# A change to a kernel

A Trainium2 kernel in raw Bass. Each change is traced through the code before it is run; then its result is given, and at the end why.

## The inputs

From the reference program:

~~~python
kernel_name = 'mk_metaformer_d2_conv_nchw1024_r4_eab985'
~~~

The reference program's inputs, by name, type and shape:

~~~text
x: float32 [4, 256, 24, 24]
L0_conv_global_token: float32 [1, 1, 64]
L0_conv_in_proj_w: float32 [256, 64]
L0_conv_conv_w: float32 [128, 4]
L0_conv_conv_b: float32 [128]
L0_conv_x_proj_w: float32 [36, 128]
L0_conv_dt_proj_w: float32 [128, 4]
L0_conv_dt_proj_b: float32 [128]
L0_conv_A_log: float32 [128, 16]
L0_conv_D: float32 [128]
L0_conv_out_proj_w: float32 [64, 128]
L0_ffn_router_w: float32 [8, 256]
L0_ffn_w_gate: float32 [8, 256, 512]
L0_ffn_w_up: float32 [8, 256, 512]
L0_ffn_w_down: float32 [8, 512, 256]
L0_ffn_sg: float32 [256, 512]
L0_ffn_su: float32 [256, 512]
L0_ffn_sd: float32 [512, 256]
L1_conv_global_token: float32 [1, 1, 64]
L1_conv_in_proj_w: float32 [256, 64]
L1_conv_conv_w: float32 [128, 4]
L1_conv_conv_b: float32 [128]
L1_conv_x_proj_w: float32 [36, 128]
L1_conv_dt_proj_w: float32 [128, 4]
L1_conv_dt_proj_b: float32 [128]
L1_conv_A_log: float32 [128, 16]
L1_conv_D: float32 [128]
L1_conv_out_proj_w: float32 [64, 128]
L1_ffn_router_w: float32 [8, 256]
L1_ffn_w1: float32 [8, 256, 1024]
L1_ffn_b1: float32 [8, 1024]
L1_ffn_w2: float32 [8, 1024, 256]
L1_ffn_b2: float32 [8, 256]
~~~

## The kernel

This version passes the check below. Parts that the changes do not touch are left out, as marked.

~~~python
from contextlib import ExitStack
import concourse.bass as bass
from concourse import mybir
F32 = mybir.dt.float32
I32 = mybir.dt.int32
U32 = mybir.dt.uint32
ALU = mybir.AluOpType
ACT = mybir.ActivationFunctionType
AX_X = mybir.AxisListType.X
P = 128
B, C, H, W = 4, 256, 24, 24
HW = H * W
TT = 96
ROWS = TT // W
TPB = HW // TT
NT = B * TPB
GT = 3
R = 2
DM, DI, DS, DC, DR = C // 4, 128, 16, 4, 4
LSEQ = HW * R * R + 1
BANK = 512
CPB = 5
NCH = B * CPB
TC = 462
PAD = DC - 1
LPAD = PAD + CPB * TC
CW = TC + PAD
NG, DG = 4, 32
NM, NS = 4, 4
ITEMS = NG * NM
REP_ROWS = 2 * NG + 2 * NM
# ... lines 32 to 47 left out
NE, TOPK = 8, (2, 1)
# ... lines 49 to 55 left out
CAP = -(-3 * B * HW // (2 * NE))
CT = 108
CTILES = CAP // CT
assert CTILES * CT == CAP and RTILES % 2 == 0 and STILES % 2 == 0 and B * HW % P == 0
assert NE * CAP + B * HW <= SLOTS0
assert R * DM == P and NS * DG == P and CPB * TC >= LSEQ and NG * DG == DI and NM * NS == DS and TC <= BANK
def memory(nc, ctx, phase, used):
    def sb(name, shape, dt=F32):
        return ctx.enter_context(nc.sbuf_tensor(f"{phase}_{name}", shape, dt))
    def ps(name, shape, dt=F32):
        return ctx.enter_context(nc.psum_tensor(f"{phase}_{name}", shape, dt))
    def sem(name):
# ... lines 68 to 84 stand in the diff
    NW = 13
    routed = g["xs"][B * HW:SLOTS0, :].rearrange("(n p r) c -> n p (r c)", p=P, r=4)
    def sync(sp):
# ... lines 88 to 113 stand in the diff
        pool.memset(g["sel"][:, :, :], 0.0).then_inc(pool_steps, 1)
        pool.wait_ge(pool_steps, 3)
        pool.affine_select(out=g["ident"][:, :], in_=g["ident"][:, :], compare_op=ALU.not_equal, fill=1.0,
                           base=0, pattern=[[-1, P]], channel_multiplier=1).then_inc(ident_ready, 1)
        for l in range(2):
            pool.memset(g["mamba"][l]["wz"][0:DM, :], 0.0).then_inc(wz_zeroed, 1)
        pool.memset(zero[:, :], 0.0).then_inc(zeroed, 1)
# ... lines 121 to 126 left out
    def tensor(pe, t):
        b, j = divmod(t, TPB)
        if t == 0:
# ... lines 130 to 178 stand in the diff
    def gpsimd_tile(pool, t):
        if t >= NB:
            pool.wait_ge(ready, t - NB + 1)
        for c in range(top):
            if t >= NB:
                pool.wait_ge(fetched[c][t % NB], 16 * (t // NB))
# ... lines 185 to 196 stand in the diff
        for c in range(top):
            last = c == top - 1
            dve.wait_ge(fetched[c][t % NB], times)
            if c:
                dve.wait_ge(part_ready, t + 1)
            dst = T[:, t, :] if last else part[:, t % NB, :]
            ins = nc.vector.scalar_tensor_tensor(out=dst, in0=rows[:, t % NB, c, :], scalar=g["share"][:, c, t:t + 1],
                                                 in1=src, op0=ALU.mult, op1=ALU.add)
            if not last:
                ins.then_inc(part_ready, 1)
                src = part[:, t % NB, :]
            elif not shared:
                ins.then_inc(ready, 1)
        if shared:
            ins.then_inc(summed, 1)
            dve.wait_ge(summed, t + 1)
            dve.wait_ge(s_fetched[t % NB], times)
# ... lines 214 to 329 stand in the diff
        T, m, sel = g["T"], g["mamba"][l], g["sel"]
        xs = sb("xs", [P, CW - 1])
# ... lines 332 to 335 left out
        rep = sb("rep", [P, 2 * REP_ROWS, TC])
        dbu, hc = sb("dbu", [P, 4, TC]), sb("hc", [P, HCD, TC])
        hcp, last = sb("hcp", [P, HCP, TC]), sb("last", [P, NP_, TC])
        carry = sb("carry", [P, ITEMS])
        y = sb("y", [P, (NCH + 1) * TC])
# ... lines 341 to 346 stand in the diff
        front_mm, front_act, front_dve, front_pool = sem("front_mm"), sem("front_act"), sem("front_dve"), sem("front_pool")
# ... lines 348 to 353 left out
        half_ready, vare_ready, rstd_ready = sem("half_ready"), sem("vare_ready"), sem("rstd_ready")
        MM_U, MM_Z, MM_DT, MM_BC, MMS = 1, 2, 3, 4, 4
# ... lines 356 to 361 stand in the diff
                return tile[:, k % UBUFS, :]
            return tile[:, bass.ds(eng.snap(k % UBUFS), 1), :]
        @block.sync
        def _(sp):
            def load_xs(k):
                for s in range(2):
                    src = g["seq"][bass.ds(k, 1), :, s:s + CW - 1].rearrange("o c n -> (o c) n")
# ... lines 369 to 375 left out
            def store_bc(k):
                rows = bc_scratch(k).rearrange("o w n -> (o w) n")
                sp.wait_ge(front_act, START + ACTS * k + A_BC)
                sp.dma_start(rows, bc[:, :]).then_inc(bc_stored, 16)
            def store_dt(k):
                sp.wait_ge(front_pool, START + k + 1)
                for q in range(NG):
                    rows = g["dt_rows"].rearrange("(d w q) n -> q d w n", w=2, q=NG)[q]
                    sp.dma_start(rows, dd[q * DG:(q + 1) * DG, :, :]).then_inc(dt_stored, 16)
            def replicate_bc(k):
                rows, row = bc_scratch(k), rep_row(k)
                sp.wait_ge(bc_stored, 16 * (k + 1))
                for s in range(NS):
                    src = rows.rearrange("o (s w) n -> s (o w n)", s=NS)[s:s + 1]
                    sp.dma_start(rep[s * DG:(s + 1) * DG, bass.ds(row + 2 * NG, 2 * NM), :].rearrange("p w n -> p (w n)"),
                                 src.broadcast_to([DG, 2 * NM * TC])).then_inc(rep_loaded, 16)
            def replicate_dt(k):
                row = rep_row(k)
                src = g["dt_rows"].rearrange("(d w) n -> d (w n)", d=DG)
                sp.wait_ge(dt_stored, 16 * NG * (k + 1))
# ... lines 396 to 412 stand in the diff
                replicas_before = sp.snap(replicas)
                items_before = START + ITEMS * k
# ... lines 415 to 424 left out
                store_bc(k + 2)
# ... lines 426 to 431 stand in the diff
                pe.sem_inc(s, START)
            def prep_u(k):
                pe.wait_ge(xs_loaded, 32 * (k + 1))
                pe.wait_ge(front_dve, START + DVES * k)
                nc.tensor.matmul(front[:, 0, 0:TC], m["wu"][:, 0, :], xs[:, 0:TC], start=True, stop=False)
                nc.tensor.matmul(front[:, 0, 0:TC], m["wu"][:, 1, :], xs[:, 2:2 + TC],
                                 start=False, stop=True).then_inc(front_mm, 1)
            def prep_z(k):
                nc.tensor.matmul(front[:, 1, 0:TC], m["wz"][:, :], xs[:, 2:2 + TC],
                                 start=True, stop=True).then_inc(front_mm, 1)
            def prep_dt(k):
                pe.wait_ge(front_act, START + ACTS * k + A_Z)
                nc.tensor.matmul(front[:, 0, 0:TC], m["wdt"][:, :], chunk_of(pe, u, k),
                                 start=True, stop=True).then_inc(front_mm, 1)
# ... lines 446 to 456 stand in the diff
                pe.wait_ge(y_ready, START + k)
                nc.tensor.matmul(ysum[:, 0:TC], m["diag"][:, :], chunk_of(pe, u, k), start=True, stop=False)
                for at, i in enumerate(SUM_ORDER):
                    end = at == ITEMS - 1
# ... lines 461 to 481 left out
                    mm = nc.tensor.matmul(out[:, q, :], yp[:, b % 2, q, j * TT:(j + 1) * TT], m["wout"][:, :],
                                          start=True, stop=True, skip_group_check=True)
# ... lines 484 to 489 left out
        def _(act):
# ... lines 491 to 499 left out
            def prep_silu(k):
                act.wait_ge(front_mm, START + MMS * k + MM_Z)
                act.wait_ge(y_ready, START + k - UBUFS + 1)
                nc.scalar.activation(out_of(u, k), front[:, 0, 0:TC], ACT.Silu, bias=conv_b).then_inc(front_act, 1)
                nc.scalar.activation(out_of(sz, k), front[:, 1, 0:TC], ACT.Silu).then_inc(front_act, 1)
# ... lines 505 to 511 left out
            def prep_one(k):
                act.wait_ge(front_act, START + ACTS * k + A_EXP)
                nc.scalar.activation(front[:, 0, 0:TC], ex[:, :], ACT.Copy, bias=1.0).then_inc(front_act, 1)
# ... lines 515 to 517 left out
            def prep_bc(k):
                act.wait_ge(front_mm, START + MMS * k + MM_BC)
# ... lines 520 to 531 stand in the diff
                    k = pair * 2 + par
                    act.wait_ge(rep_loaded, 16 * REPS * (k + 1))
                    for i in range(ITEMS):
                        free = i - STATE_GAP[i]
                        before = 0 if free >= 0 else 1
                        free %= ITEMS
# ... lines 538 to 555 left out
            for b in range(B):
# ... lines 557 to 559 left out
                for i in range(R):
                    src, dst = planes(b, i)
                    nc.scalar.activation(dst, src, ACT.Copy).then_inc(unshuffled, 1)
        @block.gpsimd
        def _(pool):
            for s in (dbu_ready, front_pool, hcp_ready):
                pool.sem_inc(s, START)
            at = pool.alloc_register(f"pool_row{l}")
            def prep(k):
                pool.wait_ge(front_dve, START + DVES * k + D_DT)
                if isinstance(k, int):
                    u_k = u[:, k % UBUFS, :]
                else:
# ... lines 573 to 579 stand in the diff
                    first = par * REP_ROWS
                    pool.wait_ge(rep_loaded, 16 * REPS * (k + 1))
                    def read_out(i):
                        n = ON_POOL.index(i)
                        pool.wait_ge(scan_done, START + ITEMS * k + i + 1)
# ... lines 585 to 587 left out
                    for i in range(ITEMS):
                        pool.wait_ge(scan_done, START + ITEMS * k + i - 3)
                        pool.tensor_tensor(dbu[:, i % 4, :], rep[:, first + NG + i // NM, :], rep[:, first + 2 * NG + i % NM, :],
                                           ALU.mult).then_inc(dbu_ready, 1)
                        if i == AT_DTU:
                            prep(k + 1)
                        if i - 3 in ON_POOL:
                            read_out(i - 3)
# ... lines 596 to 603 stand in the diff
                pool.tensor_tensor(g["rstd"][:, own], vare[:, own], mhalf[:, :], ALU.pow).then_inc(rstd_ready, 1)
        @block.vector
        def _(dve):
# ... lines 607 to 609 left out
            def prep_rr(k):
                dve.wait_ge(front_act, START + ACTS * k + A_ONE)
                nc.vector.scalar_tensor_tensor(out=rr[:, :], in0=front[:, 0, 0:TC], scalar=1.0, in1=ex[:, :],
                                               op0=ALU.subtract, op1=ALU.subtract).then_inc(front_dve, 1)
            def prep_dt(k):
                done = START + DVES * k
                dve.wait_ge(front_act, START + ACTS * k + A_LN)
                dve.wait_ge(front_dve, done + D_R)
                nc.vector.tensor_tensor(front[:, 1, 0:TC], front[:, 1, 0:TC], rr[:, :], ALU.subtract).then_inc(front_dve, 1)
                if not (isinstance(k, int) and k == 0):
# ... lines 620 to 628 stand in the diff
                own = y[:, k * TC:(k + 1) * TC] if isinstance(k, int) else y[:, bass.ds(k * TC, TC)]
                nc.vector.tensor_tensor(own, ysum[:, 0:TC], chunk_of(dve, sz, k + UBUFS - 1), ALU.mult).then_inc(y_ready, 1)
            nc.vector.memset(ysum[:, 0:TC], 0.0).then_inc(gate_zeroed, 1)
            nc.vector.memset(sz[:, UBUFS - 1, :], 0.0).then_inc(gate_zeroed, 1)
            dve.wait_ge(gate_zeroed, 2)
            with dve.Fori(0, B) as b:
# ... lines 635 to 691 left out
                    nc.vector.tensor_scalar(vare[:, own], g["mv"][:, own, 1], 1e-5, None, ALU.add).then_inc(vare_ready, 1)
def phase_route(nc, a, g, l, prefetch):
    top = TOPK[l]
    with ExitStack() as ctx:
        sb, ps, sem = memory(nc, ctx, f"route{l}", g["used"])
        T, ident = g["T"], g["ident"]
        mv, rstd = g["mv"], g["rstd"]
# ... lines 699 to 701 left out
        lg, best, which = sb("lg", [TT, NT, NE]), sb("best", [TT, NT, NE]), sb("which", [TT, NT, NE], U32)
# ... lines 703 to 705 left out
        both, picked = sb("both", [TT, NE, NT]), sb("picked", [TT, NE, NT])
        before, ones = sb("before", [TT, TT]), sb("ones", [TT, TT])
# ... lines 708 to 710 left out
        tiles, ends, first = sb("tiles", [TT, NE]), sb("ends", [TT, NE]), sb("first", [TT, NE])
        slotf, kept = sb("slotf", [TT, 2, NT]), sb("kept", [TT, NT])
        token, base = sb("token", [TT, NT]), sb("base", [TT, NT])
        tile_id, passed, owner = sb("tile_id", [1, RTILES, NE]), sb("passed", [1, RTILES, NE]), sb("owner", [1, RTILES])
        dif, ee, den, prob = sb("dif", [TT, NT, NE]), sb("ee", [TT, NT, NE]), sb("den", [TT, NT]), sb("prob", [TT, NT])
        tp, lgp = ps("tp", [P, 2, BANK]), ps("lgp", [TT, B, BANK])
        rank_ps, tot_ps = ps("rank", [TT, BANK]), ps("tot_ps", [TT, BANK])
        top_steps = sem("top_steps")
        xn_ready, turned, xT_ready, scored = sem("xn_ready"), sem("turned"), sem("xT_ready"), sem("scored")
        consts, wr_loaded, one_ready, counted = sem("consts"), sem("wr_loaded"), sem("one_ready"), sem("counted")
        steps, exp_asked, exp_ready, slots_ready = sem("steps"), sem("exp_asked"), sem("exp_ready"), sem("slots_ready")
        straight = sem("straight")
        block = ctx.enter_context(nc.Block())
        @block.sync
        def _(sp):
            sp.dma_start(wr[:, :, :], a[f"L{l}_wrT"].rearrange("(k p) e -> p k e", p=P)).then_inc(wr_loaded, 16)
            prefetch(sp)
            if l == 0:
                for t in range(NT):
                    sp.wait_ge(xn_ready, t + 1)
                    sp.dma_start(g["xs"][t * TT:(t + 1) * TT, :], xn[:, t, :]).then_inc(straight, 16)
                sp.wait_ge(straight, 16 * NT)
# ... lines 733 to 772 left out
        def _(act):
            for t in range(NT):
                act.wait_ge(turned, t + 1)
                if t >= 2:
                    act.wait_ge(scored, t - 1)
                nc.scalar.activation(xT[:, t % 2, :], tp[:, t % 2, 0:2 * TT], ACT.Copy).then_inc(xT_ready, 1)
            act.wait_ge(exp_asked, 1)
            if l == 0:
                nc.scalar.activation(ee[:, :, 0], dif[:, :, 0], ACT.Exp).then_inc(exp_ready, 1)
            else:
                nc.scalar.activation(ee[:, :, :], dif[:, :, :], ACT.Exp).then_inc(exp_ready, 1)
# ... lines 784 to 872 left out
    sb, ps, sem = memory(nc, ctx, "weights0", g["used"])
# ... lines 874 to 877 left out
        for which, src in ((0, w_g), (1, w_u)):
# ... lines 879 to 890 left out
        sb, ps, sem = memory(nc, ctx, "experts0", g["used"])
        ident, wgu, wd = g["ident"], w["gu"], w["d"]
        xs, xT = sb("xs", [P, 2, C]), sb("xT", [P, 2, C])
        sg, h, hT, eo = sb("sg", [P, 2, F0]), sb("h", [P, 2, F0]), sb("hT", [P, 2, F0]), sb("eo", [P, 2, C])
        tp, gate, up = ps("tp", [P, BANK]), ps("gate", [P, 2, BANK]), ps("up", [P, 2, BANK])
        htp, down = ps("htp", [P, BANK]), ps("down", [P, 2, BANK])
        sent = sem("sent")
        x_loaded, stored = [sem("x_loaded0"), sem("x_loaded1")], [sem("stored0"), sem("stored1")]
        turned, xT_ready, gate_done, up_done = sem("turned"), sem("xT_ready"), sem("gate_done"), sem("up_done")
        sg_ready, h_ready, h_turned, hT_ready = sem("sg_ready"), sem("h_ready"), sem("h_turned"), sem("hT_ready")
        down_done, eo_ready = sem("down_done"), sem("eo_ready")
        block = ctx.enter_context(nc.Block())
# ... lines 903 to 906 left out
        def _(pool):
            scatter(nc, pool, g, TOPK[0], sent)
# ... lines 909 to 1048 left out
        def _(dve):
            dve.sem_inc(h_ready, START)
            with dve.Fori(0, TILES // 2) as i:
                for off in range(2):
                    n, par, _ = tile(i, off)
                    dve.wait_ge(sg_ready, n + 1)
                    dve.wait_ge(up_done, n + 1)
                    dve.wait_ge(h_turned, START + n - 1)
                    nc.vector.tensor_tensor(h[:, par, :], sg[:, par, :], up[:, par, :], ALU.mult).then_inc(h_ready, 1)
def weights1(nc, a, g, ctx):
    sb, ps, sem = memory(nc, ctx, "weights1", g["used"])
# ... lines 1060 to 1076 left out
        sb, ps, sem = memory(nc, ctx, "experts1", g["used"])
        ident = g["ident"]
        w1, w2, b1, b2, w_loaded, bias_loaded = (w[n] for n in ("1", "2", "b1", "b2", "loaded", "bias_loaded"))
        xs, xT = sb("xs", [CT, 2, CTILES, C]), sb("xT", [P, 2, 2, CAP])
        hT, eo = sb("hT", [P, FC1, CAP]), sb("eo", [CT, 2, CTILES, C])
        tp, hid, down = ps("tp", [P, 2, BANK]), ps("hid", [P, 2, BANK]), ps("down", [P, 2, BANK])
        sent = sem("sent")
        x_loaded, stored = ([sem(f"{n}{i}") for i in range(2)] for n in ("x_loaded", "stored"))
        turned, xT_ready, hid_done, hT_ready = sem("turned"), sem("xT_ready"), sem("hid_done"), sem("hT_ready")
        down_done, eo_ready = sem("down_done"), sem("eo_ready")
        block = ctx.enter_context(nc.Block())
# ... lines 1088 to 1142 left out
        def _(act):
            act.sem_inc(hT_ready, START)
            act.wait_ge(bias_loaded, 32)
            def body(e, par, m, last):
                act.wait_ge(down_done, START + CTILES * e)
                for f in range(FC1):
                    bias = b1[:, e, f:f + 1] if isinstance(e, int) else b1[:, bass.ds(e, 1), f:f + 1]
                    act.wait_ge(hid_done, FC1 * e + f + 1)
                    nc.scalar.activation(hT[:, f, :], hid[:, f % 2, 0:CAP], ACT.Gelu,
                                         bias=bias).then_inc(hT_ready, 1)
            every(act, body)
# ... lines 1154 to 1174 left out
        def _(pool):
            def body(e, par, m, last):
                rows = e * CAP if isinstance(e, int) else pool.snap(e * CAP)
                pool.wait_ge(eo_ready, START + CTILES * (e + 1))
                pool.dma_start(g["eo"][bass.ds(rows, CAP), :].rearrange("(i p) c -> p i c", p=CT),
                               eo[:, par, :, :]).then_inc(stored[par], 16)
            scatter(nc, pool, g, TOPK[1], sent)
            every(pool, body)
            for par in range(2):
                pool.wait_ge(stored[par], 16 * (NE // 2))
def phase_output(nc, a, g):
    with ExitStack() as ctx:
        sb, ps, sem = memory(nc, ctx, "output", g["used"])
        yc = sb("yc", [P, B * 2, HW])
        tp = ps("tp", [P, 4, BANK])
        turned, copied, stored = sem("turned"), sem("copied"), sem("stored")
        tiles = combined_tiles(nc, a, g, ctx, 1)
        block = ctx.enter_context(nc.Block())
        @block.gpsimd
        def _(pool):
            for t in range(NT):
                tiles["gpsimd_tile"](pool, t)
        @block.vector
        def _(dve):
            for t in range(NT):
                tiles["vector"](dve, t)
        @block.tensor
        def _(pe):
            for t in range(NT):
                pe.wait_ge(tiles["ready"], t + 1)
                if t >= 4:
                    pe.wait_ge(copied, t - 3)
                for k in range(2):
                    mm = nc.tensor.transpose(tp[:, t % 4, k * TT:(k + 1) * TT], g["T"][:, t, k * P:(k + 1) * P],
                                             g["ident"][0:TT, 0:TT])
                mm.then_inc(turned, 1)
        @block.scalar
        def _(act):
            for t in range(NT):
                b, j = divmod(t, TPB)
                act.wait_ge(turned, t + 1)
                nc.scalar.activation(yc[:, 2 * b:2 * b + 2, j * TT:(j + 1) * TT],
                                     tp[:, t % 4, 0:2 * TT].rearrange("p (k n) -> p k n", k=2), ACT.Copy).then_inc(copied, 1)
        @block.sync
        def _(sp):
            for b in range(B):
                sp.wait_ge(copied, TPB * (b + 1))
                sp.dma_start(a["out"][b].rearrange("(k p) h w -> p k (h w)", p=P),
                             yc[:, 2 * b:2 * b + 2, :]).then_inc(stored, 16)
            sp.wait_ge(stored, 16 * B)
def build(nc, a):
    with ExitStack() as ctx:
        sb, ps, sem = memory(nc, ctx, "all", [])
        g = {"used": [], "T": sb("T", [TT, NT, C]), "ident": sb("ident", [P, P]), "fold": sb("fold", [P, DG]),
             "sel": sb("sel", [P, NG, P]), "mamba": []}
        for l in range(2):
            g["mamba"].append({n: sb(f"m{l}_{n}", s) for n, s in (
                ("wu", [P, 2, DI]), ("wz", [P, DI]), ("wdt", [P, DI]), ("wbc", [P, 2 * DS]),
                ("wout", [P, DM]), ("vec", [P, 3]), ("diag", [P, DI]), ("acol", [P, ITEMS]))})
        g["seq"] = nc.dram_tensor("seq_scratch", (NCH + 3, DM, CW), F32, kind="Internal").ap()
        g["dt_rows"] = nc.dram_tensor("dt_rows", (2 * P, TC), F32, kind="Internal").ap()
        g["bc_rows"] = nc.dram_tensor("bc_rows", (2, 2 * DS, TC), F32, kind="Internal").ap()
        g["xs"] = nc.dram_tensor("slot_rows", (SLOTS0, C), F32, kind="Internal").ap()
        g["eo"] = nc.dram_tensor("expert_rows", (SLOTS0, C), F32, kind="Internal").ap()
        g["slot"] = sb("slot", [TT, 2, NT], I32)
        g["share"] = sb("share", [TT, 2, NT])
# ... lines 1241 to 1247 stand in the diff
                g["xn"] = ffn.enter_context(nc.sbuf_tensor(f"xn{l}", [TT, NT, C], F32))
                w, prefetch = weights(nc, a, g, ffn)
                phase_route(nc, a, g, l, prefetch)
                phase_experts(nc, a, g, w)
            if l == 0:
                nc.clear_and_free_semaphores(g["used"])
# ... lines 1254 to 1289 left out
~~~

## The check

Each version is built for the chip and then run in the instruction-level simulator with its race detector on. The run must end, and the outputs must be finite and agree with the reference within bounds. A version can fail by a data race, a semaphore race, a deadlock, NaN or inf, wrong values, a read of memory that it has not written, or a refusal by the build. The simulator fills memory that was never written with NaN and refuses most reads of bytes that still belong to an earlier tile. The race detector takes semaphore waits and drains, with what follows from them, as order. Queue order serves between TensorE's matmuls and transposes, except in the row-tile case below; on another engine it does not order a compute instruction's write after an earlier compute instruction's read, whatever the distance. It also counts as data races, when nothing orders them, two engines on one PSUM bank and 32-partition quadrant, reads included; two matmuls from different row tiles of one tiling mode into one bank and quadrant; and two Pool instructions in which different Q7 cores both read or both write the same 16 partitions, the cores being counted from each operand's start partition. A wait on an engine's compute instruction covers its earlier compute instructions. Most reads of SBUF or PSUM bytes last written under another tensor's name are refused, padding included.

## Change 1, to the kernel above

~~~diff
--- before.py
+++ after.py
@@ -68,17 +68,19 @@
         used.append(nc.alloc_semaphore(f"{phase}_{name}"))
         return used[-1]
     return sb, ps, sem
-def x_tiles(nc, a, g, ctx):
+def x_tiles(nc, a, g, ctx, room, tp, wp):
     sb, ps, sem = memory(nc, ctx, "setup", g["used"])
-    xc = sb("xc", [P, B * 2, HW])
-    raw = [{n: sb(f"raw{l}_{n}", s) for n, s in (
-        ("winT", [P, DI]), ("cw", [P, 2, DI]), ("alog", [P, ITEMS]),
-        ("wxT", [DR, DI]), ("wdtT", [DR, DI]))} for l in range(2)]
+    xc = room[:, 0:2 * B * HW].rearrange("p (k n) -> p k n", k=2 * B)
+    raw, at = [], 2 * B * HW
+    for l in range(2):
+        raw.append({"winT": room[:, at:at + DI],
+                    "cw": room[:, at + DI:at + 3 * DI].rearrange("p (k n) -> p k n", k=2),
+                    "wxT": room[0:DR, at + 3 * DI:at + 4 * DI], "wdtT": room[0:DR, at + 4 * DI:at + 5 * DI],
+                    "alog": room[:, at + 5 * DI:at + 5 * DI + ITEMS]})
+        at += 5 * DI + ITEMS
     zero = sb("zero", [P, 4 * C])
-    tp = ps("tp", [P, 4, BANK])
-    wp = ps("wp", [P, BANK])
     ready, zeroed, zero_stored = sem("t_copied"), sem("zeroed"), sem("zero_stored")
-    x_loaded, w_loaded = [sem(f"x_loaded{b}") for b in range(B)], sem("w_loaded")
+    x_loaded, w_loaded = [sem(f"x_loaded{b}") for b in range(B)], [sem(f"w_loaded{l}") for l in range(2)]
     ident_ready, x_turned = sem("ident_ready"), sem("x_turned")
     fold_multiplied, pool_steps, exp_ready, act_copied = sem("fold_multiplied"), sem("pool_steps"), sem("exp_ready"), sem("act_copied")
     wz_zeroed, sel_ready, vec_steps = sem("wz_zeroed"), sem("sel_ready"), sem("vec_steps")
@@ -88,26 +90,30 @@
         for b in range(B):
             sp.dma_start(xc[:, 2 * b:2 * b + 2, :],
                          a["x"][b].rearrange("(k p) h w -> p k (h w)", p=P)).then_inc(x_loaded[b], 16)
+    def sync_weights(sp, l):
         sp.wait_ge(wz_zeroed, 2)
-        for l in range(2):
-            w, m = raw[l], g["mamba"][l]
-            for s in range(2):
-                sp.dma_start(w["winT"][s * DM:(s + 1) * DM, :], a[f"L{l}_winT"][:, 0:DI]).then_inc(w_loaded, 16)
-                for pair in range(2):
-                    tap = a[f"L{l}_cwT"][2 * pair + s:2 * pair + s + 1, :].broadcast_to([DM, DI])
-                    sp.dma_start(w["cw"][s * DM:(s + 1) * DM, pair, :], tap).then_inc(w_loaded, 16)
-            sp.dma_start(m["wz"][DM:P, :], a[f"L{l}_winT"][:, DI:2 * DI]).then_inc(w_loaded, 16)
-            sp.dma_start(w["alog"][:, :], a[f"L{l}_alog"]).then_inc(w_loaded, 16)
-            sp.dma_start(w["wxT"][:, :], a[f"L{l}_xpw"][0:DR, :]).then_inc(w_loaded, 16)
-            sp.dma_start(w["wdtT"][:, :], a[f"L{l}_dtwT"]).then_inc(w_loaded, 16)
-            sp.dma_start(m["wbc"][:, :], a[f"L{l}_bcT"]).then_inc(w_loaded, 16)
-            sp.dma_start(m["wout"][:, :], a[f"L{l}_woT"]).then_inc(w_loaded, 16)
-            sp.dma_start(m["vec"][:, :], a[f"L{l}_vec"]).then_inc(w_loaded, 16)
-        sp.wait_ge(zeroed, 1)
+        w, m = raw[l], g["mamba"][l]
+        for s in range(2):
+            sp.dma_start(w["winT"][s * DM:(s + 1) * DM, :], a[f"L{l}_winT"][:, 0:DI]).then_inc(w_loaded[l], 16)
+            for pair in range(2):
+                tap = a[f"L{l}_cwT"][2 * pair + s:2 * pair + s + 1, :].broadcast_to([DM, DI])
+                sp.dma_start(w["cw"][s * DM:(s + 1) * DM, pair, :], tap).then_inc(w_loaded[l], 16)
+        sp.dma_start(m["wz"][DM:P, :], a[f"L{l}_winT"][:, DI:2 * DI]).then_inc(w_loaded[l], 16)
+        sp.dma_start(w["alog"], a[f"L{l}_alog"]).then_inc(w_loaded[l], 16)
+        sp.dma_start(w["wxT"], a[f"L{l}_xpw"][0:DR, :]).then_inc(w_loaded[l], 16)
+        sp.dma_start(w["wdtT"], a[f"L{l}_dtwT"]).then_inc(w_loaded[l], 16)
+        sp.dma_start(m["wbc"][:, :], a[f"L{l}_bcT"]).then_inc(w_loaded[l], 16)
+        sp.dma_start(m["wout"][:, :], a[f"L{l}_woT"]).then_inc(w_loaded[l], 16)
+        sp.dma_start(m["vec"][:, :], a[f"L{l}_vec"]).then_inc(w_loaded[l], 16)
+    def sync_zero(sp):
         for n in range(routed.shape[0]):
             sp.dma_start(routed[n], zero[:, :]).then_inc(zero_stored, 16)
-    def sync_end(sp):
         sp.wait_ge(zero_stored, 16 * routed.shape[0])
+    def room_free(sp):
+        sp.wait_ge(x_turned, NT)
+        sp.wait_ge(fold_multiplied, 2)
+        sp.wait_ge(exp_ready, 2)
+        sp.wait_ge(vec_steps, 8)
     def gpsimd(pool):
         pool.memset(g["ident"][:, :], 0.0).then_inc(pool_steps, 1)
         pool.memset(g["fold"][:, :], 0.0).then_inc(pool_steps, 1)
@@ -130,49 +136,53 @@
             pe.wait_ge(ident_ready, 1)
         if j == 0:
             pe.wait_ge(x_loaded[b], 16)
-        if t >= 4:
-            pe.wait_ge(ready, t - 3)
+        if t >= 3:
+            pe.wait_ge(ready, t - 2)
         for k in range(2):
-            mm = nc.tensor.transpose(tp[0:TT, t % 4, k * P:(k + 1) * P],
+            mm = nc.tensor.transpose(tp[0:TT, t % 3, k * P:(k + 1) * P],
                                      xc[:, 2 * b + k, j * TT:(j + 1) * TT], g["ident"][:, :])
         mm.then_inc(x_turned, 1)
-    def tensor_end(pe):
-        pe.wait_ge(w_loaded, 16 * 2 * NW)
-        for l in range(2):
-            if l == 1:
-                pe.wait_ge(act_copied, 1)
-            nc.tensor.matmul(wp[:, 0:DI], raw[l]["wxT"][:, :], raw[l]["wdtT"][:, :],
-                             start=True, stop=True).then_inc(fold_multiplied, 1)
-    def scalar_end(act):
-        act.wait_ge(w_loaded, 16 * 2 * NW)
-        for l in range(2):
-            nc.scalar.activation(g["mamba"][l]["acol"][:, :], raw[l]["alog"][:, :], ACT.Exp).then_inc(exp_ready, 1)
-            act.wait_ge(fold_multiplied, l + 1)
-            nc.scalar.activation(g["mamba"][l]["wdt"][:, :], wp[:, 0:DI], ACT.Copy).then_inc(act_copied, 1)
-    def scalar(act, t):
-        act.wait_ge(x_turned, t + 1)
-        nc.scalar.activation(g["T"][:, t, :], tp[0:TT, t % 4, 0:C], ACT.Copy).then_inc(ready, 1)
-    def vector_end(dve):
-        dve.wait_ge(w_loaded, 16 * 2 * NW)
-        for l in range(2):
-            m = g["mamba"][l]
-            nc.vector.tensor_scalar(m["diag"][:, :], g["ident"][:, :], m["vec"][:, 2:3], None, ALU.mult).then_inc(vec_steps, 1)
-            for pair in range(2):
-                nc.vector.tensor_tensor(m["wu"][:, pair, :], raw[l]["winT"][:, :], raw[l]["cw"][:, pair, :],
-                                        ALU.mult).then_inc(vec_steps, 1)
-            dve.wait_ge(exp_ready, l + 1)
-            nc.vector.tensor_scalar(m["acol"][:, :], m["acol"][:, :], -1.0, None, ALU.mult).then_inc(vec_steps, 1)
+    def tensor_weights(pe, l):
+        pe.wait_ge(w_loaded[l], 16 * NW)
+        if l == 1:
+            pe.wait_ge(act_copied, 1)
+        nc.tensor.matmul(wp[:, 0:DI], raw[l]["wxT"], raw[l]["wdtT"],
+                         start=True, stop=True).then_inc(fold_multiplied, 1)
+    def scalar_weights(act, l):
+        act.wait_ge(w_loaded[l], 16 * NW)
+        nc.scalar.activation(g["mamba"][l]["acol"][:, :], raw[l]["alog"], ACT.Exp).then_inc(exp_ready, 1)
+        act.wait_ge(fold_multiplied, l + 1)
+        nc.scalar.activation(g["mamba"][l]["wdt"][:, :], wp[:, 0:DI], ACT.Copy).then_inc(act_copied, 1)
+    def vector(dve, t):
+        dve.wait_ge(x_turned, t + 1)
+        nc.vector.tensor_copy(g["T"][:, t, :], tp[0:TT, t % 3, 0:C]).then_inc(ready, 1)
+    def vector_weights(dve, l):
+        dve.wait_ge(w_loaded[l], 16 * NW)
+        m = g["mamba"][l]
+        nc.vector.tensor_scalar(m["diag"][:, :], g["ident"][:, :], m["vec"][:, 2:3], None, ALU.mult).then_inc(vec_steps, 1)
+        for pair in range(2):
+            nc.vector.tensor_tensor(m["wu"][:, pair, :], raw[l]["winT"], raw[l]["cw"][:, pair, :],
+                                    ALU.mult).then_inc(vec_steps, 1)
+        dve.wait_ge(exp_ready, l + 1)
+        nc.vector.tensor_scalar(m["acol"][:, :], m["acol"][:, :], -1.0, None, ALU.mult).then_inc(vec_steps, 1)
     def nothing(*_):
         pass
-    return {"ready": ready, "sync": sync, "sync_end": sync_end, "gpsimd": gpsimd, "gpsimd_tile": nothing, "tensor": tensor,
-            "tensor_end": tensor_end, "scalar": scalar, "scalar_end": scalar_end, "vector": nothing, "vector_end": vector_end}
-def combined_tiles(nc, a, g, ctx, l):
+    return {"ready": ready, "sync": sync, "sync_weights": sync_weights, "sync_zero": sync_zero, "room_free": room_free,
+            "gpsimd": gpsimd, "gpsimd_tile": nothing, "tensor": tensor, "tensor_weights": tensor_weights, "scalar": nothing,
+            "scalar_weights": scalar_weights, "vector": vector, "vector_weights": vector_weights,
+            "zero": zero, "zeroed": zeroed, "act_copied": act_copied, "vec_steps": vec_steps}
+def combined_tiles(nc, a, g, ctx, l, room=None):
     top, shared = TOPK[l], l == 0
     NB = 4
     sb, ps, sem = memory(nc, ctx, f"combine{l}", g["used"])
     T = g["T"]
-    rows, srow = sb("rows", [TT, NB, top, C]), sb("srow", [TT, NB, C])
-    part = sb("part", [TT, NB, C])
+    if room is None:
+        rows, part = sb("rows", [TT, NB, top, C]), sb("part", [TT, NB, C])
+    else:
+        at = NB * top * C
+        rows = room[0:TT, 0:at].rearrange("p (n k c) -> p n k c", n=NB, k=top)
+        srow = room[0:TT, at:at + NB * C].rearrange("p (n c) -> p n c", n=NB)
+        part = room[0:TT, at + NB * C:at + 2 * NB * C].rearrange("p (n c) -> p n c", n=NB)
     fetched = [[sem(f"fetched{c}_{i}") for i in range(NB)] for c in range(top)]
     s_fetched = [sem(f"s_fetched{i}") for i in range(NB)]
     ready, part_ready, summed = sem("ready"), sem("part_ready"), sem("summed")
@@ -185,12 +195,16 @@
             at = g["slot"][:, c if shared else 1, t:t + 1]
             pool.indirect_dma_start(out=rows[:, t % NB, c, :], out_offset=None, in_=g["eo"][:, :],
                                     in_offset=bass.IndirectOffsetOnAxis(ap=at, axis=0)).then_inc(fetched[c][t % NB], 16)
-    def sync(sp):
-        if shared:
-            for t in range(NT):
-                if t >= NB:
-                    sp.wait_ge(ready, t - NB + 1)
-                sp.dma_start(srow[:, t % NB, :], g["eo"][t * TT:(t + 1) * TT, :]).then_inc(s_fetched[t % NB], 16)
+    def scalar(act, t):
+        first = range(NB) if t == 0 else range(t + NB - 1, t + NB)
+        for n in first:
+            if n >= NT:
+                continue
+            if n >= NB:
+                act.wait_ge(ready, n - NB + 1)
+            act.dma_start(srow[:, n % NB, :], g["eo"][n * TT:(n + 1) * TT, :]).then_inc(s_fetched[n % NB], 16)
+    def room_free(sp):
+        sp.wait_ge(ready, NT)
     def vector(dve, t):
         times = 16 * (t // NB + 1)
         src = T[:, t, :]
@@ -214,116 +228,8 @@
             nc.vector.tensor_tensor(T[:, t, :], T[:, t, :], srow[:, t % NB, :], ALU.add).then_inc(ready, 1)
     def nothing(*_):
         pass
-    return {"ready": ready, "sync": sync, "sync_end": nothing, "gpsimd": nothing, "gpsimd_tile": gpsimd_tile, "tensor": nothing,
-            "tensor_end": nothing, "scalar": nothing, "scalar_end": nothing, "vector": vector, "vector_end": nothing}
-def phase_sequence(nc, a, g, l):
-    with ExitStack() as ctx:
-        sb, ps, sem = memory(nc, ctx, f"seq{l}", g["used"])
-        T = g["T"]
-        tiles = x_tiles(nc, a, g, ctx) if l == 0 else combined_tiles(nc, a, g, ctx, 0)
-        ready = tiles["ready"]
-        stats, mv = sb("stats", [TT, NT, 6]), sb("mv", [TT, NT, 2])
-        vare, rstd, mhalf = sb("vare", [TT, NT]), sb("rstd", [TT, NT]), sb("mhalf", [TT, GT])
-        tn = sb("tn", [TT, 2 * GT, R * R, DM])
-        sq = sb("sq", [DM, B + 1, LPAD])
-        token = sb("token", [DM, 1])
-        tp = ps("tp", [P, 2, BANK])
-        stat_steps, vare_ready, half_ready, rstd_ready = sem("stat_steps"), sem("vare_ready"), sem("half_ready"), sem("rstd_ready")
-        tn_ready, turned, placed = sem("tn_ready"), sem("turned"), sem("placed")
-        padded, token_loaded, stored = sem("padded"), sem("token_loaded"), sem("stored")
-        LAG = 2 * GT - 1
-        block = ctx.enter_context(nc.Block())
-        @block.gpsimd
-        def _(pool):
-            tiles["gpsimd"](pool)
-            pool.memset(mhalf[:, :], -0.5).then_inc(half_ready, 1)
-            pool.memset(sq[:, 0:B, 0:PAD], 0.0).then_inc(padded, 1)
-            pool.memset(sq[:, 0:B, PAD + LSEQ:LPAD], 0.0).then_inc(padded, 1)
-            pool.memset(sq[:, B, 0:CW], 0.0).then_inc(padded, 1)
-            pool.wait_ge(token_loaded, 16)
-            pool.tensor_copy(sq[:, 0:B, PAD:PAD + 1], token[:, :].unsqueeze(1).broadcast_to([DM, B, 1])).then_inc(padded, 1)
-            pool.wait_ge(half_ready, 1)
-            def power(k):
-                own = slice(k * GT, (k + 1) * GT)
-                pool.wait_ge(vare_ready, k + 1)
-                pool.tensor_tensor(rstd[:, own], vare[:, own], mhalf[:, :], ALU.pow).then_inc(rstd_ready, 1)
-            for t in range(NT):
-                tiles["gpsimd_tile"](pool, t)
-                if t > GT and t % GT == 1:
-                    power(t // GT - 1)
-            power(NT // GT - 1)
-        @block.vector
-        def _(dve):
-            def statistics(t):
-                dve.wait_ge(ready, t + 1)
-                nc.vector.bn_stats(stats[:, t, :], T[:, t, :]).then_inc(stat_steps, 1)
-            def normalise(k):
-                dve.wait_ge(rstd_ready, k + 1)
-                for t in range(k * GT, (k + 1) * GT):
-                    if t >= 2 * GT:
-                        dve.wait_ge(turned, t - 2 * GT + 1)
-                    nc.vector.tensor_scalar(tn[:, t % (2 * GT), :, :], T[:, t, :].rearrange("p (c q) -> p q c", q=R * R), mv[:, t, 0:1], rstd[:, t:t + 1],
-                                            ALU.subtract, ALU.mult).then_inc(tn_ready, 1)
-            for k in range(NT // GT):
-                first, end = k * GT, (k + 1) * GT
-                for t in range(first, end):
-                    tiles["vector"](dve, t)
-                    if t > first:
-                        statistics(t - 1)
-                statistics(end - 1)
-                dve.wait_ge(stat_steps, end + first)
-                for t in range(first, end):
-                    nc.vector.bn_aggr(mv[:, t, :], stats[:, t, :]).then_inc(stat_steps, 1)
-                dve.wait_ge(stat_steps, 2 * end)
-                nc.vector.tensor_scalar(vare[:, first:end], mv[:, first:end, 1], 1e-6, None, ALU.add).then_inc(vare_ready, 1)
-                if k >= 1:
-                    normalise(k - 1)
-            normalise(NT // GT - 1)
-            tiles["vector_end"](dve)
-        @block.tensor
-        def _(pe):
-            for s in range(NT + LAG):
-                if s < NT:
-                    tiles["tensor"](pe, s)
-                t = s - LAG
-                if t >= 0:
-                    pe.wait_ge(tn_ready, t + 1)
-                    if t >= 2:
-                        pe.wait_ge(placed, 2 * (t - 1))
-                    for i in range(R):
-                        both = tn[:, t % (2 * GT), R * i:R * i + R, :].rearrange("p q c -> p (q c)")
-                        mm = nc.tensor.transpose(tp[:, t % 2, i * TT:(i + 1) * TT], both, g["ident"][0:TT, 0:TT])
-                    mm.then_inc(turned, 1)
-            tiles["tensor_end"](pe)
-        @block.scalar
-        def _(act):
-            for s in range(NT + LAG):
-                if s < NT:
-                    tiles["scalar"](act, s)
-                t = s - LAG
-                if t < 0:
-                    continue
-                b, j = divmod(t, TPB)
-                act.wait_ge(turned, t + 1)
-                at = PAD + 1 + j * TT * R * R
-                dst = sq[:, b, at:at + TT * R * R].rearrange("c (h i w q) -> c q i h w", h=ROWS, i=R, w=W, q=R)
-                for q in range(R):
-                    src = tp[q * DM:(q + 1) * DM, t % 2, 0:TT * R].rearrange("c (i h w) -> c i h w", i=R, h=ROWS)
-                    nc.scalar.activation(dst[:, q], src, ACT.Copy).then_inc(placed, 1)
-            tiles["scalar_end"](act)
-        @block.sync
-        def _(sp):
-            sp.dma_start(token[:, :], a[f"L{l}_token"]).then_inc(token_loaded, 16)
-            tiles["sync"](sp)
-            sp.wait_ge(padded, 4)
-            for k in range(NCH, NCH + 3):
-                sp.dma_start(g["seq"][k], sq[:, B, 0:CW]).then_inc(stored, 16)
-            for b in range(B):
-                sp.wait_ge(placed, 2 * TPB * (b + 1))
-                for c in range(CPB):
-                    sp.dma_start(g["seq"][CPB * b + c], sq[:, b, c * TC:c * TC + CW]).then_inc(stored, 16)
-            sp.wait_ge(stored, 16 * (NCH + 3))
-            tiles["sync_end"](sp)
+    return {"ready": ready, "gpsimd": nothing, "gpsimd_tile": gpsimd_tile, "tensor": nothing, "scalar": scalar,
+            "vector": vector, "room_free": room_free}
 def phase_mamba(nc, a, g, l):
     with ExitStack() as ctx:
         sb, ps, sem = memory(nc, ctx, f"mamba{l}", g["used"])
@@ -341,6 +247,11 @@
         yp = rep[:, REP_ROWS:2 * REP_ROWS, :].rearrange("p r n -> p (r n)")[:, 0:2 * R * R * HW].rearrange(
             "p (b q n) -> p b q n", b=2, q=R * R)
         stats, vare, mhalf = sb("stats", [TT, NT, 6]), sb("vare", [TT, NT]), sb("mhalf", [TT, GT])
+        smv, srstd = sb("smv", [TT, NT, 2]), sb("srstd", [TT, NT])
+        tn = sb("tn", [TT, 2 * GT, R * R, DM])
+        token = sb("token", [DM, 1])
+        room = rep[:, REP_ROWS:2 * REP_ROWS, :].rearrange("p r n -> p (r n)")
+        sq = y[0:DM, 0:B * LPAD].rearrange("c (b n) -> c b n", b=B)
         state = ps("state", [P, BANKS, BANK])
         ysum, front = ps("ysum", [P, BANK]), ps("front", [P, 2, BANK])
         xs_loaded, rep_loaded, bc_stored, dt_stored = sem("xs_loaded"), sem("rep_loaded"), sem("bc_stored"), sem("dt_stored")
@@ -356,6 +267,16 @@
         A_U, A_Z, A_ABS, A_RELU, A_EXP, A_ONE, A_BC, A_LN, ACTS = 1, 2, 3, 4, 5, 6, 7, 8, 8
         D_R, D_LR, D_DT, DVES = 1, 2, 3, 3
         REPS = 2 * NS
+        turn = state[:, 0:2, :]
+        tiles = x_tiles(nc, a, g, ctx, room, state[:, 2:5, :], ysum) if l == 0 else combined_tiles(nc, a, g, ctx, 0, room)
+        ready = tiles["ready"]
+        sstat_steps, svare_ready, srstd_ready = sem("sstat_steps"), sem("svare_ready"), sem("srstd_ready")
+        tn_ready, turned, placed = sem("tn_ready"), sem("turned"), sem("placed")
+        padded, token_loaded = sem("padded"), sem("token_loaded")
+        seq_stored, seq_rest = [sem(f"seq_stored{k}") for k in range(3)], sem("seq_rest")
+        LAG = 2 * GT - 1
+        RESTS = NCH - 3 + (3 if l == 0 else 0)
+        AT_W, AT_U0, AT_DT0, AT_U1, AT_DT1, AT_RR0, AT_DTU0 = ((7, 11, 14, 18, 20, 5, 19), (99, 10, 10, 14, 14, 4, 17))[l]
         block = ctx.enter_context(nc.Block())
         def chunk_of(eng, tile, k):
             if isinstance(k, int):
@@ -396,17 +317,48 @@
                 for s in range(NS):
                     sp.dma_start(rep[s * DG:(s + 1) * DG, bass.ds(row, 2 * NG), :].rearrange("p w n -> p (w n)"),
                                  src).then_inc(rep_loaded, 16)
+            def store_seq(b, c):
+                k = b * CPB + c
+                sp.wait_ge(placed, 2 * (b * TPB + min(c + 2, TPB)))
+                sp.dma_start(g["seq"][k], sq[:, b, c * TC:c * TC + CW]).then_inc(seq_stored[k] if k < 3 else seq_rest, 16)
+            sp.dma_start(token[:, :], a[f"L{l}_token"]).then_inc(token_loaded, 16)
+            if l == 0:
+                tiles["sync"](sp)
+                tiles["sync_weights"](sp, 0)
+                sp.wait_ge(tiles["zeroed"], 1)
+                for k in range(NCH, NCH + 3):
+                    sp.dma_start(g["seq"][k], tiles["zero"][0:DM, 0:CW]).then_inc(seq_rest, 16)
             replicas = sp.alloc_register(f"replicas{l}")
+            sp.wait_ge(padded, 3)
+            store_seq(0, 0)
+            sp.wait_ge(seq_stored[0], 16)
             load_xs(0)
+            store_seq(0, 1)
+            store_seq(0, 2)
+            sp.wait_ge(seq_stored[1], 16)
             sp.wait_ge(front_mm, START + MM_Z)
             load_xs(1)
+            if l == 0:
+                tiles["sync_weights"](sp, 1)
+            for c in range(3, CPB):
+                store_seq(0, c)
             store_bc(0)
             replicate_bc(0)
+            for c in range(CPB - 2):
+                store_seq(1, c)
             store_dt(0)
+            for c in range(CPB - 2, CPB):
+                store_seq(1, c)
             replicate_dt(0)
+            sp.wait_ge(seq_stored[2], 16)
             sp.wait_ge(front_mm, START + MMS + MM_Z)
             load_xs(2)
             store_bc(1)
+            for b in range(2, B):
+                for c in range(CPB):
+                    store_seq(b, c)
+            sp.wait_ge(seq_rest, 16 * RESTS)
+            tiles["room_free"](sp)
             with sp.Fori(0, NCH) as k:
                 sp.reg_mul(replicas, k, 16 * REPS)
                 sp.reg_add(replicas, replicas, 16 * REPS)
@@ -426,6 +378,8 @@
             sp.wait_ge(rep_loaded, 16 * REPS * (NCH + 1))
             sp.wait_ge(bc_stored, 16 * (NCH + 2))
             sp.wait_ge(xs_loaded, 32 * (NCH + 3))
+            if l == 0:
+                tiles["sync_zero"](sp)
         @block.tensor
         def _(pe):
             for s in (front_mm, hc_summed, hcp_summed, projected):
@@ -446,11 +400,36 @@
             def prep_bc(k):
                 nc.tensor.matmul(front[0:2 * DS, 1, 0:TC], m["wbc"][:, :], chunk_of(pe, u, k),
                                  start=True, stop=True).then_inc(front_mm, 1)
-            for k in range(2):
-                prep_u(k)
-                prep_z(k)
-                prep_dt(k)
-                prep_bc(k)
+            for s in range(NT + LAG):
+                if s < NT:
+                    tiles["tensor"](pe, s)
+                if s == AT_W:
+                    tiles["tensor_weights"](pe, 0)
+                t = s - LAG
+                if t >= 0:
+                    pe.wait_ge(tn_ready, t + 1)
+                    if t >= 2:
+                        pe.wait_ge(placed, 2 * (t - 1))
+                    for i in range(R):
+                        both = tn[:, t % (2 * GT), R * i:R * i + R, :].rearrange("p q c -> p (q c)")
+                        mm = nc.tensor.transpose(turn[:, t % 2, i * TT:(i + 1) * TT], both, g["ident"][0:TT, 0:TT])
+                    mm.then_inc(turned, 1)
+                if s == AT_U0:
+                    if l == 0:
+                        pe.wait_ge(tiles["vec_steps"], 4)
+                    prep_u(0)
+                    prep_z(0)
+                if s == AT_DT0:
+                    prep_dt(0)
+                    prep_bc(0)
+                if s == AT_U1:
+                    prep_u(1)
+                    prep_z(1)
+                if s == AT_DT1:
+                    prep_dt(1)
+                    prep_bc(1)
+            if l == 0:
+                tiles["tensor_weights"](pe, 1)
             with pe.Fori(0, NCH) as k:
                 prep_u(k + 2)
                 prep_z(k + 2)
@@ -520,12 +499,36 @@
                 if not (isinstance(k, int) and k == 0):
                     act.wait_ge(bc_stored, 16 * k)
                 nc.scalar.activation(bc[:, :], front[0:2 * DS, 1, 0:TC], ACT.Copy).then_inc(front_act, 1)
-            for k in range(2):
-                prep_silu(k)
+            def prep_rest(k):
                 prep_exp(k)
                 prep_one(k)
                 prep_bc(k)
                 prep_ln(k)
+            for s in range(NT + LAG):
+                if s < NT:
+                    tiles["scalar"](act, s)
+                if s == AT_W:
+                    tiles["scalar_weights"](act, 0)
+                t = s - LAG
+                if t >= 0:
+                    b, j = divmod(t, TPB)
+                    act.wait_ge(turned, t + 1)
+                    to = PAD + 1 + j * TT * R * R
+                    dst = sq[:, b, to:to + TT * R * R].rearrange("c (h i w q) -> c q i h w", h=ROWS, i=R, w=W, q=R)
+                    for q in range(R):
+                        src = turn[q * DM:(q + 1) * DM, t % 2, 0:TT * R].rearrange("c (i h w) -> c i h w", i=R, h=ROWS)
+                        nc.scalar.activation(dst[:, q], src, ACT.Copy).then_inc(placed, 1)
+                if s == AT_U0:
+                    prep_silu(0)
+                if s == AT_DT0:
+                    prep_rest(0)
+                if s == AT_U1:
+                    prep_silu(1)
+                if s == AT_DT1:
+                    prep_rest(1)
+            if l == 0:
+                tiles["scalar_weights"](act, 1)
+            act.wait_ge(placed, 2 * NT)
             nc.scalar.preload_act_table_set("exp_and_others")
             with act.Fori(0, NCH // 2) as pair:
                 for par in range(2):
@@ -573,7 +576,24 @@
                     pool.reg_add(at, pool.snap(k % UBUFS), 0)
                     u_k = u[:, bass.ds(pool.snap(at), 1), :]
                 pool.tensor_tensor(dd[:, 1, :], dd[:, 0, :], u_k, ALU.mult).then_inc(front_pool, 1)
-            prep(0)
+            tiles["gpsimd"](pool)
+            pool.memset(mhalf[:, :], -0.5).then_inc(half_ready, 1)
+            pool.memset(sq[:, :, 0:PAD], 0.0).then_inc(padded, 1)
+            pool.memset(sq[:, :, PAD + LSEQ:LPAD], 0.0).then_inc(padded, 1)
+            pool.wait_ge(token_loaded, 16)
+            pool.tensor_copy(sq[:, :, PAD:PAD + 1], token[:, :].unsqueeze(1).broadcast_to([DM, B, 1])).then_inc(padded, 1)
+            pool.wait_ge(half_ready, 1)
+            def power(k):
+                own = slice(k * GT, (k + 1) * GT)
+                pool.wait_ge(svare_ready, k + 1)
+                pool.tensor_tensor(srstd[:, own], vare[:, own], mhalf[:, :], ALU.pow).then_inc(srstd_ready, 1)
+            for t in range(NT):
+                tiles["gpsimd_tile"](pool, t)
+                if t > GT and t % GT == 1:
+                    power(t // GT - 1)
+                if t == AT_DTU0:
+                    prep(0)
+            power(NT // GT - 1)
             with pool.Fori(0, NCH // 2) as pair:
                 for par in range(2):
                     k = pair * 2 + par
@@ -596,8 +616,6 @@
                     for i in ON_POOL:
                         if i + 3 >= ITEMS:
                             read_out(i)
-            pool.memset(mhalf[:, :], -0.5).then_inc(half_ready, 1)
-            pool.wait_ge(half_ready, 1)
             for k in range(NT // GT):
                 own = slice(k * GT, (k + 1) * GT)
                 pool.wait_ge(vare_ready, k + 1)
@@ -620,9 +638,44 @@
                     dve.wait_ge(dt_stored, 16 * NG * k)
                 dve.wait_ge(front_dve, done + D_LR)
                 nc.vector.tensor_tensor(dd[:, 0, :], front[:, 1, 0:TC], rx[:, :], ALU.add).then_inc(front_dve, 1)
-            for k in range(2):
-                prep_rr(k)
-                prep_dt(k)
+            def statistics(t):
+                dve.wait_ge(ready, t + 1)
+                nc.vector.bn_stats(stats[:, t, :], T[:, t, :]).then_inc(sstat_steps, 1)
+            def normalise(k):
+                dve.wait_ge(srstd_ready, k + 1)
+                for t in range(k * GT, (k + 1) * GT):
+                    if t >= 2 * GT:
+                        dve.wait_ge(turned, t - 2 * GT + 1)
+                    nc.vector.tensor_scalar(tn[:, t % (2 * GT), :, :], T[:, t, :].rearrange("p (c q) -> p q c", q=R * R), smv[:, t, 0:1], srstd[:, t:t + 1],
+                                            ALU.subtract, ALU.mult).then_inc(tn_ready, 1)
+            for k in range(NT // GT):
+                first, end = k * GT, (k + 1) * GT
+                for t in range(first, end):
+                    tiles["vector"](dve, t)
+                    if t > first:
+                        statistics(t - 1)
+                statistics(end - 1)
+                dve.wait_ge(sstat_steps, end + first)
+                for t in range(first, end):
+                    nc.vector.bn_aggr(smv[:, t, :], stats[:, t, :]).then_inc(sstat_steps, 1)
+                dve.wait_ge(sstat_steps, 2 * end)
+                nc.vector.tensor_scalar(vare[:, first:end], smv[:, first:end, 1], 1e-6, None, ALU.add).then_inc(svare_ready, 1)
+                if k == AT_RR0:
+                    prep_rr(0)
+                    prep_dt(0)
+                if k >= 1:
+                    normalise(k - 1)
+                if l == 0 and k == 2:
+                    tiles["vector_weights"](dve, 0)
+            normalise(NT // GT - 1)
+            prep_rr(1)
+            prep_dt(1)
+            if l == 0:
+                tiles["vector_weights"](dve, 1)
+                dve.wait_ge(tiles["act_copied"], 2)
+            for k in range(3):
+                dve.wait_ge(seq_stored[k], 16)
+            dve.wait_ge(seq_rest, 16 * RESTS)
             def gate(k):
                 dve.wait_ge(hc_summed, START + ND * k)
                 dve.wait_ge(hcp_summed, START + NP_ * k)
@@ -1241,7 +1294,6 @@
         g["mv"], g["rstd"] = sb("mv", [TT, NT, 2]), sb("rstd", [TT, NT])
         g["owner"] = sb("owner", [1, STILES + RTILES], I32)
         for l in range(2):
-            phase_sequence(nc, a, g, l)
             phase_mamba(nc, a, g, l)
             with ExitStack() as ffn:
                 weights, phase_experts = ((weights0, phase_experts0), (weights1, phase_experts1))[l]
~~~

### Trace

1. The hunks, in order.
 - `x_tiles`: `xc` and the raw weights become views of `room`, `tp` becomes three banks passed in, `wp` is passed in, and `w_loaded` is split per layer.
 - Its sync, tensor, scalar and vector ends become per-layer functions. The T copy moves from ScalarE to VectorE. `room_free` is new.
 - `combined_tiles`: `rows`, `srow` and `part` may be views of `room`; the `srow` DMAs move to the ACT queue.
 - `phase_sequence` is removed.
 - `phase_mamba`: adds `smv`, `srstd`, `tn` and `token`, the views `room` (second half of `rep`) and `sq` (in `y`), and `turn` and `tp` inside `state`, with `wp` = `ysum`.
 - The five queues gain the sequence loop, with chunks 0 and 1 prepared at steps AT_*.

2. Do the views fit? `rep`'s half is 16*462 = 7392 floats. `xc` takes 8*576 = 4608 and the raw weights 2*(640+16) = 1312, so 5920. Combine takes 2048+1024+1024 = 4096. `sq` is 4*2313 = 9252 against `y`'s 21*462 = 9702. All are views of one named tensor, so no foreign bytes are read. `state[:, 2:5]` needs five banks; BANKS is left out, though 5 with `ysum` and `front` makes eight.

3. Space: `tn` adds 6144 bytes, `zero` 4096 at l=0, the others about 300. HCD, HCP and other buffers are left out, so the total cannot be formed.

4. Counts. The 13 DMAs per layer are winT 2, cw 4, then wz, alog, wxT, wdtT, wbc, wout and vec, matching `NW`. `seq_rest` gets k = 3..19 (17) and three zero rows at l=0, equal to RESTS, and is awaited only in full. `vec_steps` is 4 per layer, so PE's 4 and the room's 8 are right.

5. Does `store_seq` send columns before they are placed? Tile j fills 4+384j up to 4+384(j+1). Chunk c ends at 462(c+1)+3: 465, 927, 1389, 1851, 2313. These need 2, 3, 4, 5 and 6 tiles, exactly `min(c + 2, TPB)`. Pads and token are covered by `sp.wait_ge(padded, 3)`. The l=1 zero chunks remain in DRAM from l=0.

6. Who overwrites `sq`? `gate` writes `y`, but VectorE first waits all three `seq_stored` and `seq_rest`, which follow SP's waits on `padded` and `placed`. Who overwrites `room`? `replicate_*(1)` inside the SP loop, after `room_free`. At l=0 this covers PE's reads of `xc`, the fold, the exponentials and VectorE's products; at l=1 `ready` NT covers VectorE's reads. Chunk 0's replicas go to the first half.

7. PSUM. `tp` slot t%3 waits `ready >= t-2`, so tile t-3 is copied. `turn` slot t%2 waits `placed >= 2(t-1)`, so tile t-2 is placed. ScalarE's loop writes to `state` follow `act.wait_ge(placed, 2 * NT)`; VectorE's `tp` reads precede through `tn_ready` and `turned`. The `ysum` memset waits `act_copied` 2, and the second fold waits `act_copied` 1. No bank conflict appears.

8. Reused `stats`, `vare`, `mhalf`: the late `bn_stats` overwrites `stats` after `dve.wait_ge(sstat_steps, 2 * end)`; late `vare` writes follow `srstd_ready` 8. `tn` slot t%6 waits `turned >= t-5`. Late T writes follow PE results, after PE's `tn_ready` waits.

9. Does l=0 deadlock? PE at s does tensor(s) before transposing t=s-5, whose group g needs x tiles only to 3g+5 <= s. At s=7 the fold and ScalarE's exp meet; VectorE's `vector_weights(0)` at k=2 needs only those, and PE's `vec_steps` 4 comes at s=11. VectorE's k=5 needs tile 17. PE reaches tensor(17) with t=11 needing `placed` 20, already given by ScalarE's s=14 before `prep_rest(0)`. Pool's `prep(0)` at t=19 follows power(5) and needs only VectorE's k=5.

10. End of l=0: `normalise(7)` tile 23 needs `turned` 18, tile 17 at PE s=22, needing `placed` 32, tile 15, placed by ScalarE at s=20 before `prep_rest(1)`. That closes even if ScalarE then waits for VectorE.

11. Does l=1 deadlock? ScalarE now issues `srow`: step s sends n=s+3 after `ready >= s`. `prep_rest(0)` runs at s=10, having sent up to n=13, but VectorE's `prep_rr(0)` at k=4 comes after tile 14, whose row goes out at s=11. If `prep_ln` waited for D_R, this would hang. Its three lines (515 to 517) are left out.

12. What can those lines hold? VectorE takes the logarithm from `front[:, 1]`, so `prep_ln` writes the bank that ScalarE's own `prep_bc` read. A same-engine write after a read needs order, hence a wait on A_BC. A three-line function has room for one wait. A D_R wait alone would leave that read unordered. Reading bank 0 without D_R would collide with `prep_rr`, so its input is presumably `ex`. This indicates no D_R wait, though it remains an inference.

13. On that reading: ScalarE s=10 finishes on PE's s=10 and on `ready` 10, which VectorE gives in k=3, and sends rows 14 onward. At s=14 PE transposes tile 9 after `normalise(3)` in k=4, and `prep_u(1)` waits `front_dve` START+3, which k=4 gives. ScalarE's `prep_bc(1)` needs `bc_stored` 16; SP first needs `placed` 12 and chunk 0's MM_Z and A_BC, all given at s=10. `prep_rest(1)` then leaves ScalarE free for rows 18 to 23.

14. Pool at l=1: power(3) is at t=13, needing tile 11's group; tile 14 is gathered next; `prep(0)` at t=17 needs k=4. `normalise(4)` needs power(4) at t=16. VectorE's `prep_dt(1)` needs `dt_stored` 64: SP's `store_dt(0)` follows stores needing `placed` 20, tile 9. All close.

15. SP: `load_xs(0..2)` each follow their own `seq_stored`. Chunk 1 also awaits MM_Z of chunk 0, issued at PE's U0 step after `xs_loaded` 32. Nothing SP awaits depends on its later DMAs. VectorE's final waits come after all tiles are normalised.

16. Weights: `wz`'s zero half reaches PE through SP's `wz_zeroed` wait and `w_loaded`. `wdt` precedes A_Z on ScalarE. `vec` is covered by ScalarE's `w_loaded` wait. The seq rows' `zero` is written before `zeroed`. Plain DMAs on ACT are HWDGE by the Trainium skill's DMA page; Pool gathers stay on GpSimd.

17. Weighing: no race or wrong count is found. The riskiest access is `srow` issued from ScalarE behind `prep_rest` at l=1; it closes if `prep_ln` waits A_BC alone, as its size and bank suggest. The uncounted space is a smaller risk. The forecast is a pass.

Verdict before the run: it passes the check (chance of passing: 77 in 100).

### Result

The version passed the check. It also gave the right result on a Trainium2 chip.

## Why change 1 passed

A near version failed with a data race:

~~~text
RaceCondition: Single-core race (core 0)
WRITE(mamba0_state) without proper synchronization with prior op READ(mamba0_state) which is Activation instruction #63, but this WRITE is only synchronized with Activation instructions through #62.
Prior Instruction I-898 : ACT Activation wait:S[mamba0_turned]>=23 out=[dt.float32@mamba0_y_set+8479:[[9702, 64], [48, 2], [96, 4], [2, 24]]] in=[dt.float32@mamba0_state_set:[[2560, 64], [1, 192]], 0, 1, 0] func=ActivationFunctionType.Copy  update:S[mamba0_placed]++1
[cut]
~~~

From that version to this one:

~~~diff
--- before.py
+++ after.py
@@ -529,4 +529,5 @@
             if l == 0:
                 tiles["scalar_weights"](act, 1)
+            act.wait_ge(placed, 2 * NT)
             nc.scalar.preload_act_table_set("exp_and_others")
             with act.Fori(0, NCH // 2) as pair:
~~~

`turn = state[:, 0:2, :]` makes the sequence transposes share PSUM with the scan's `state`. The last copies out of `turn` end just before ScalarE enters its main loop, so the reuse hangs on `act.wait_ge(placed, 2 * NT)`: 2*24 = 48, every copy.

The near version differs only by lacking that line. Its message names the unprotected read: the copy waiting `turned` >= 23 is tile 22. The output offset agrees: 3*2313 + 4 + 4*384 = 8479, batch 3, j = 4, q = 0, bank 22 % 2 = 0.

The order stops at #62. ScalarE's wait for tile 23 implies PE's `pe.wait_ge(placed, 2 * (t - 1))` at 44, which covers tiles 0 to 21. #62 is then likely tile 21's second copy, and #63 is tile 22's first.

The message does not name the writer. It is likely a ScalarE write in the main loop, whose lines are left out. The deciding rule comes from the check's text: outside TensorE, queue order does not order a compute instruction's write after an earlier compute instruction's read; the message applies it. The full wait supplies that order. Whether the near version errs on a chip: not run.

The trace in hindsight. Step 7 decided it: it quoted `act.wait_ge(placed, 2 * NT)` as the line that lets the loop reuse `state`. The message's 2560 floats per partition confirm its five banks, also assumed in step 2. 

Step 7 rested on left-out loop lines for the writes to `state`. Steps 11 to 13 and 17 rested on a guess about `prep_ln`; the pass settles that layer 1 does not hang, though not that `prep_ln` waits A_BC alone. Step 3 left space open, and the build settles it. Step 6 took the row choice of `rep_row` unseen, and step 8 the late `T` writes; the pass shows no race there.

To carry over. When a prologue borrows banks of a PSUM tensor that a later loop writes, check that the loop's queue is ordered after the prologue's last reads, by a wait for their full count as here, by an explicit drain, or by what follows from other waits; a ring's back-pressure wait covers only earlier tiles.
